# A change to a kernel

A Trainium2 kernel in raw Bass. Each change is traced through the code before it is run; then its result is given, and at the end why.

## The inputs

The reference program's inputs, by name, type and shape:

~~~text
x: float32 [6250, 64]
src: int32 [200000]
dst: int32 [200000]
edge_attr_64: float32 [200000, 64]
L0_gnn_Wl1: float32 [64, 64]
L0_gnn_bl1: float32 [64]
L0_gnn_Wr1: float32 [64, 64]
L0_gnn_br1: float32 [64]
L0_gnn_We1: float32 [64, 64]
L0_gnn_att1: float32 [64]
L0_gnn_bo1: float32 [64]
L0_gnn_Wl2: float32 [64, 64]
L0_gnn_bl2: float32 [64]
L0_gnn_Wr2: float32 [64, 64]
L0_gnn_br2: float32 [64]
L0_gnn_We2: float32 [64, 64]
L0_gnn_att2: float32 [64]
L0_gnn_bo2: float32 [64]
L0_gnn_Wskip: float32 [64, 64]
L0_gnn_bskip: float32 [64]
L1_gnn_eps: float32 []
L1_gnn_W1: float32 [64, 64]
L1_gnn_b1: float32 [64]
L1_gnn_W2: float32 [64, 64]
L1_gnn_b2: float32 [64]
L1_gnn_gamma: float32 [64]
L1_gnn_beta: float32 [64]
L2_gnn_qk_w: float32 [64, 64]
L2_gnn_qk_b: float32 [64]
L2_gnn_v_w: float32 [64, 64]
L2_gnn_v_b: float32 [64]
L2_gnn_o_w: float32 [64, 64]
L2_gnn_o_b: float32 [64]
L2_gnn_ln_g: float32 [64]
L2_gnn_ln_b: float32 [64]
L3_gnn_W1: float32 [64, 128]
L3_gnn_b1: float32 [128]
L3_gnn_W2: float32 [128, 64]
L3_gnn_b2: float32 [64]
~~~

## The kernel

This version passes the check below. Parts that the changes do not touch are left out, as marked.

~~~python
import concourse.bass as bass
from concourse import mybir
from contextlib import ExitStack
import numpy as np
F32 = mybir.dt.float32
BF16 = mybir.dt.bfloat16
I32 = mybir.dt.int32
I16 = mybir.dt.int16
ALU = mybir.AluOpType
ACT = mybir.ActivationFunctionType
AX = mybir.AxisListType
P = 128
N = 6250
D = 64
E = 200000
NT = -(-N // P)
NP = NT * P
GE = 512
GC = GE // P
# ... lines 20 to 22 left out
NGP = NGC * P
TB = 7
RING = 8
DRAIN = 5
HB = 2 * NT
HALF = P // 2
VCOLS = -(-(NG * NT + 2 * RING + DRAIN) // P)
VTAB = VCOLS * P
IDLE = HB - 1
CT = 4
NQ = EP // (CT * P)
WD = 32
WB = 8
PACK = 1024
NW = NP // WD
NWC = -(-NW // P)
NWP = NWC * P
NCC = -(-CT * NQ // P)
# ... lines 41 to 49 stand in the diff
        self.nc, self.ctx = nc, ctx
    def sb(self, name, shape, dt=F32, ctx=None):
        return (ctx or self.ctx).enter_context(self.nc.sbuf_tensor(name, shape, dt))
    def ps(self, name, shape, dt=F32, ctx=None):
        return (ctx or self.ctx).enter_context(self.nc.psum_tensor(name, shape, dt))
    def sem(self, name):
        self.sems.append(self.held.enter_context(self.nc.semaphore(name)))
        return self.sems[-1]
def phase(build_phase):
    def phased(nc, k, *args, **kw):
        k.held, k.sems = ExitStack(), []
        build_phase(nc, k, *args, **kw)
        with nc.Block() as block:
            @block.gpsimd
            def _(pool):
                for sem in k.sems:
                    pool.sem_clear(sem)
# ... lines 67 to 71 left out
def load_nodes(nc, k, x_d, x_sb, ident, identb, iota_node, ones):
    s_x, s_z, s_pool = k.sem("x_loaded"), k.sem("x_zeroed"), k.sem("const_made")
    full = N // P
    with nc.Block() as block:
        @block.vector
        def _(dve):
            dve.memset(x_sb[:], 0.0).then_inc(s_z, 1)
            dve.memset(ones[:], 1.0)
        @block.sync
        def _(sp):
            sp.wait_ge(s_z, 1)
            sp.dma_start(x_sb[:, 0:full, :], x_d[0:full * P, :].rearrange("(t p) f -> p t f", p=P)).then_inc(s_x, 16)
            sp.dma_start(x_sb[0:N - full * P, full, :], x_d[full * P:N, :]).then_inc(s_x, 16)
            sp.wait_ge(s_x, 32)
        @block.gpsimd
        def _(pool):
            pool.memset(ident[:], 0.0).then_inc(s_pool, 1)
# ... lines 89 to 103 left out
def layer_norm(nc, k, tag, src, dst, tmp, st, relu_in=False, relu_out=False, add_to=None):
    s_var, s_sd = k.sem(tag + "_var"), k.sem(tag + "_sd")
    mean, var, sd, rs = (st[:, j, :] for j in range(4))
    with nc.Block() as block:
        @block.vector
        def _(dve):
# ... lines 110 to 122 left out
            dve.tensor_scalar(var[:, 0:NT], var[:, 0:NT], 1.0 / D, EPS, ALU.mult, ALU.add).then_inc(s_var, 1)
# ... lines 124 to 135 left out
        def _(act):
            act.wait_ge(s_var, 1)
            act.activation(sd[:, 0:NT], var[:, 0:NT], ACT.Sqrt).then_inc(s_sd, 1)
@phase
def linear(nc, k, tag, h, w_d, width, out, ident):
    s_w, s_one = k.sem(tag + "_w"), k.sem(tag + "_one")
    s_stage, s_tr, s_ht, s_mm = (k.sem(tag + x) for x in ("_staged", "_turned", "_ht", "_mm"))
    s_out = k.sem(tag + "_out")
    with ExitStack() as own:
# ... lines 145 to 147 left out
        turned = k.ps(tag + "_tp", [P, 1024], F32, own)
        made = k.ps(tag + "_mp", [P, 1024], F32, own)
        block = own.enter_context(nc.Block())
        @block.sync
        def _(sp):
            sp.dma_start(w_sb[:], w_d).then_inc(s_w, 16)
        @block.vector
        def _(dve):
            dve.memset(ht[D:D + 1, :], 1.0).then_inc(s_one, 1)
            with dve.Fori(0, NT // TB) as i:
                dve.tensor_copy(stage[:], h[:, bass.ds(i * TB, TB), :]).then_inc(s_stage, 1)
                dve.wait_ge(s_mm, i + 1)
                dve.tensor_copy(out[:, bass.ds(i * TB, TB), 0:width],
                                made[:, 0:TB * P].rearrange("p (t f) -> p t f", f=P)[:, :, 0:width]).then_inc(s_out, 1)
        @block.tensor
        def _(pe):
            pe.wait_ge(s_w, 16)
            pe.wait_ge(s_one, 1)
            with pe.Fori(0, NT // TB) as i:
                pe.wait_ge(s_stage, i + 1)
                pe.nop(nofuse=True)
                for j in range(TB):
                    last = pe.transpose(turned[0:D, j * P:(j + 1) * P], stage[:, j, :], ident[:])
                last.then_inc(s_tr, 1)
                pe.wait_ge(s_ht, i + 1)
                for j in range(TB):
                    last = pe.matmul(made[:, j * P:j * P + width], ht[:, j * P:(j + 1) * P], w_sb[:],
                                     start=True, stop=True)
                last.then_inc(s_mm, 1)
        @block.scalar
        def _(act):
            with act.Fori(0, NT // TB) as i:
                act.wait_ge(s_tr, i + 1)
                act.activation(ht[0:D, :], turned[0:D, 0:TB * P], ACT.Copy).then_inc(s_ht, 1)
@phase
def visit_list(nc, k, dstr_d, dst16_d, code_d, turns_sb, scr_d, ident):
    s_in, s_pad, s_16, s_mm, s_rt, s_bc = (k.sem("vl_" + x) for x in ("in", "pad", "i16", "minmax", "round", "bcast"))
    s_code, s_tr, s_c, s_out, s_io = (k.sem("vl_" + x) for x in ("code", "turned", "codei", "stored", "iota"))
    full = NG // P
    with ExitStack() as own:
        sb = lambda n, s, d=F32: k.sb("vl_" + n, s, d, own)
# ... lines 189 to 200 left out
        step = sb("step", [P, NGP])
# ... lines 202 to 211 left out
        block = own.enter_context(nc.Block())
        @block.sync
        def _(sp):
            sp.wait_ge(s_pad, 1)
            rows = dstr_d.rearrange("(g e) -> g e", e=GE)
            sp.dma_start(dst[:, 0:full, :], rows[0:full * P, :].rearrange("(a p) e -> p a e", p=P)).then_inc(s_in, 16)
            sp.dma_start(dst[0:NG - full * P, full, :], rows[full * P:NG, :]).then_inc(s_in, 16)
            sp.wait_ge(s_16, 1)
            rows16 = dst16_d.rearrange("(g e) -> g e", e=GE)
            sp.dma_start(rows16[0:full * P, :].rearrange("(a p) e -> p a e", p=P), dst16[:, 0:full, :]).then_inc(s_out, 16)
            sp.dma_start(rows16[full * P:NG, :], dst16[0:NG - full * P, full, :]).then_inc(s_out, 16)
# ... lines 223 to 229 left out
            sp.dma_start(code_d[0:lo].rearrange("(a b) -> a b", b=P), code_i[:, 0, :]).then_inc(s_out, 16)
            sp.dma_start(code_d[lo:VTAB].rearrange("(a b) -> a b", b=P), code_i[0:VCOLS - P, 1, :]).then_inc(s_out, 16)
            sp.wait_ge(s_out, 64)
        @block.gpsimd
        def _(pool):
            pool.iota(rank[:], [[P, VCOLS]], base=0, channel_multiplier=1,
                      allow_small_or_imprecise_dtypes=True).then_inc(s_io, 1)
        @block.vector
        def _(dve):
# ... lines 239 to 290 left out
            with dve.Fori(0, cols) as j:
                dve.tensor_scalar(junk[:], ends[:], rank[:, bass.ds(j, 1)], 0.0, ALU.is_le, ALU.add,
                                  accum_out=grp[:, bass.ds(j, 1)])
                dve.drain()
                dve.scalar_tensor_tensor(junk[:], starts[:], rank[:, bass.ds(j, 1)], step[:], ALU.is_le, ALU.mult,
                                         accum_out=off[:, bass.ds(j, 1)])
# ... lines 297 to 313 left out
        def _(pe):
            pe.wait_ge(s_code, 1)
            pe.transpose(tp[:, 0, :], grp[:, 0:P], ident[:])
            pe.transpose(tp[0:VCOLS - P, 1, :], grp[:, P:VCOLS], ident[:]).then_inc(s_tr, 1)
def split3(dve, src, parts, rest):
    dve.tensor_copy(parts(0), src)
    dve.drain()
    dve.tensor_tensor(rest, src, parts(0), ALU.subtract)
    dve.drain()
    dve.tensor_copy(parts(1), rest)
    dve.drain()
    dve.tensor_tensor(rest, rest, parts(1), ALU.subtract)
    dve.drain()
# ... lines 327 to 360 stand in the diff
    s_set, s_tab, s_w = k.sem(tag + "_set"), k.sem(tag + "_tab"), k.sem(tag + "_wts")
    def count(name, step, visit_delay):
        return step - visit_delay + delay[name] + 1 + FREE
    with ExitStack() as own:
# ... lines 365 to 389 stand in the diff
        aps = [k.ps(f"{tag}_aps{j}", [P, 512], F32, own) for j in range(2)]
        block = own.enter_context(nc.Block())
        @block.sync
        def _(sp):
            sp.dma_start(codes[:], code_d.rearrange("(a b) -> a b", a=1)).then_inc(s_tab, 16)
            sp.dma_start(we[:], we_d).then_inc(s_w, 16)
            sp.dma_start(att[:], att_d).then_inc(s_w, 16)
            sp.wait_ge(s_tab, 16)
# ... lines 398 to 403 stand in the diff
                    step = i * RING + u
                    if u % 2 == 0:
                        sp.reg_load(pair, words[0:1, bass.ds(i * (RING // 2) + u // 2, 1)])
                    sp.reg_alu(group, pair, CODE.bit_length() - 1 + 16 * (u % 2), ALU.logical_shift_right)
# ... lines 408 to 447 stand in the diff
            dve.wait_ge(s_set, 3)
            dve.wait_ge(s_tab, 16)
# ... lines 450 to 456 stand in the diff
            with dve.Fori(0, turns) as i:
                tiles = [dve.snap(r, min_val=0, max_val=IDLE) for r in carry]
                for u in range(RING):
                    step = i * RING + u
                    if u % 2 == 0:
                        dve.reg_load(pair, words[0:1, bass.ds(i * (RING // 2) + u // 2, 1)])
                    else:
                        dve.reg_alu(pair, pair, 16, ALU.logical_shift_right)
# ... lines 465 to 514 stand in the diff
            turns = act.value_load(turns_sb[0:1, 0:1], min_val=1, max_val=VTAB // RING)
# ... lines 516 to 525 stand in the diff
                    j = (u - 3) % 2
                    act.wait_ge(s["turned"], count("turned", step, 3))
                    act.wait_ge(s["sum"], count("sum", step, 5))
                    act.activation(wtsT[:, j, :], tps[j][:], ACT.Copy).then_inc(s["evac"], 1)
        @block.tensor
        def _(pe):
            pe.wait_ge(s_w, 32)
            for n in ("message", "score", "turned", "sum"):
                pe.sem_inc(s[n], FREE)
            pe.sem_inc(s_set, 1)
            pe.wait_ge(s_set, 3)
            turns = pe.value_load(turns_sb[0:1, 0:1], min_val=1, max_val=VTAB // RING)
            with pe.Fori(0, turns) as i:
                for u in range(RING):
                    step = i * RING + u
                    v, j = (u - 1) % RING, (u - 1) % 2
# ... lines 542 to 558 stand in the diff
                    pe.wait_ge(s["top"], count("top", step, 4))
                    for h in range(2):
                        last = pe.matmul(sps[j][:, h * (GE // 2):(h + 1) * (GE // 2)], att[:, h, :], relu[:, j, :],
                                         start=True, stop=True)
                    last.then_inc(s["score"], 1)
                    j = (u - 3) % 2
                    pe.wait_ge(s["weight"], count("weight", step, 3))
                    pe.wait_ge(s["evac"], count("evac", step, 5))
                    for c in range(GC):
                        last = pe.transpose(tps[j][:, c * P:(c + 1) * P], wts[:, j, c * P:(c + 1) * P], ident[:])
                    last.then_inc(s["turned"], 1)
                    j, v = (u - 4) % 2, (u - 4) % RING
                    pe.wait_ge(s["evac"], count("evac", step, 4))
                    pe.wait_ge(s["acc"], count("acc", step, 6))
                    for c in range(GC):
                        last = pe.matmul(aps[j][:, 0:D + 1], wtsT[:, j, c * P:(c + 1) * P], rows[:, v, c, 0:D + 1],
                                         start=(c == 0), stop=(c == GC - 1))
                    last.then_inc(s["sum"], 1)
@phase
def gat_merge(nc, k, tag, acc, top):
    s_diff, s_exp = k.sem(tag + "_merge_diff"), k.sem(tag + "_merge_exp")
    with ExitStack() as own:
        odd = k.sb(tag + "_odd_top", [P, NT], F32, own)
        both = k.sb(tag + "_both_top", [P, NT], F32, own)
        fall = k.sb(tag + "_merge_fall", [P, 2, NT], F32, own)
        wide = acc[:].rearrange("p (t b) f -> p t b f", b=2)
        tops = top[:].rearrange("p (t b) -> p t b", b=2)
        scale = lambda p, j, a: fall[p, j, a:NT].unsqueeze(2).to_broadcast([p.stop - p.start, NT - a, D + 1])
        low, high, every = slice(0, HALF), slice(HALF, P), slice(0, P)
# ... lines 588 to 602 stand in the diff
            dve.tensor_tensor(wide[low, 0:NT - 1, 1, :], wide[low, 0:NT - 1, 1, :], scale(low, 1, 1), ALU.mult)
            dve.tensor_tensor(wide[high, :, 1, :], wide[high, :, 1, :], scale(high, 1, 0), ALU.mult)
            dve.drain()
            dve.tensor_tensor(wide[low, 1:NT, 0, :], wide[low, 1:NT, 0, :], wide[low, 0:NT - 1, 1, :], ALU.add)
            dve.tensor_tensor(wide[high, :, 0, :], wide[high, :, 0, :], wide[high, :, 1, :], ALU.add)
        @block.scalar
        def _(act):
            act.wait_ge(s_diff, 1)
            act.activation(fall[:], fall[:], ACT.Exp).then_inc(s_exp, 1)
def gat_mean(nc, k, acc, out, bias_sb, st, add=None):
    with nc.Block() as block:
        @block.vector
        def _(dve):
            whole = acc[:].rearrange("p (t b) f -> p t b f", b=2)[:, :, 0, :]
            dve.tensor_scalar(st[:, 0, 0:NT], whole[:, :, D], 1e-16, None, ALU.add)
            dve.drain()
            dve.reciprocal(st[:, 1, 0:NT], st[:, 0, 0:NT])
            dve.drain()
            dve.tensor_tensor(out[:], whole[:, :, 0:D], per_node(st[:, 1, :]), ALU.mult)
            dve.drain()
            dve.tensor_tensor(out[:], out[:], bias_sb[:].unsqueeze(1).to_broadcast([P, NT, D]), ALU.add)
            if add is not None:
                dve.drain()
                dve.tensor_tensor(out[:], out[:], add[:], ALU.add)
@phase
def adjacency(nc, k, dstr_d, srcc_d, dstc_d, adj_d, mm_d, wt_d):
    s_in, s_mm, s_rt, s_bc, s_win, s_wt, s_tab = (k.sem("adj_" + x) for x in
                                                  ("in", "mm", "round", "bcast", "win", "wt", "tab"))
    s_cols, s_iota, s_set = k.sem("adj_cols"), k.sem("adj_iota"), k.sem("adj_set")
    s_hot, s_used, s_win_done, s_evac, s_st, s_at = (k.sem("adj_" + x) for x in
                                                     ("hot", "used", "window", "evac", "stored", "tile_free"))
    BIG = 4096.0
    with ExitStack() as own:
        sb = lambda n, s, d=F32: k.sb("adj_" + n, s, d, own)
# ... lines 637 to 648 left out
        with ExitStack() as prep:
# ... lines 650 to 653 left out
            part = pb("part", [P, NQ * CT], I32)
# ... lines 655 to 663 left out
            last = pb("last", [P, NWC])
# ... lines 665 to 668 left out
            def _(sp):
                sp.wait_ge(s_set, 1)
                rows = dstr_d.rearrange("(c e) -> c e", e=P)
                sp.dma_start(dst[:, 0:full, :], rows[0:full * P, :].rearrange("(a p) e -> p a e", p=P)).then_inc(s_in, 16)
                sp.dma_start(dst[0:NQ * CT - full * P, full, :], rows[full * P:NQ * CT, :]).then_inc(s_in, 16)
# ... lines 674 to 687 left out
            def _(pool):
                f = dict(allow_small_or_imprecise_dtypes=True)
                pool.iota(iota_lo[:], [[1, P]], base=0, channel_multiplier=0, **f)
                pool.iota(iota_key[:], [[1, WD * NT]], base=0, channel_multiplier=0, **f)
                pool.iota(up[:], [[1, NQ * CT]], base=1, channel_multiplier=0, **f)
                pool.iota(wlo[:], [[WD * P, NWC]], base=0, channel_multiplier=WD, **f)
                pool.iota(winbase[:], [[WD * NT, NW + 1]], base=0, channel_multiplier=0, **f)
                pool.drain().then_inc(s_iota, 1)
# ... lines 696 to 749 left out
        block = own.enter_context(nc.Block())
# ... lines 751 to 772 left out
        def _(pe):
# ... lines 774 to 777 left out
            with pe.Fori(0, NW // 2) as i:
                for b in range(2):
# ... lines 780 to 784 left out
                    with pe.Fori(q0, q1):
                        n = pe.snap(turn, min_val=1, max_val=1 << 24)
                        for c in range(CT):
                            pe.wait_ge(s_hot, n * CT + (c + 1 - CT))
                            for m, bank in enumerate(banks[b]):
                                last = pe.matmul(bank[:, 0:WB * NT], hot_lo[:, c, :],
# ... lines 791 to 793 left out
                    for bank in banks[b]:
                        last = pe.matmul(bank[:, 0:WB * NT], zero[:, 0:P], zero[:], start=False, stop=True)
                    last.then_inc(s_win_done, 1)
        @block.scalar
        def _(act):
            act.sem_inc(s_evac, 2)
            with act.Fori(0, NT) as t:
                act.wait_ge(s_at, t + 1)
                slot = act.snap(t & 1, min_val=0, max_val=1)
                with act.Fori(0, P // WD // 2) as i:
                    for b in range(2):
                        w = i * 2 + b
                        act.wait_ge(s_win_done, t * (P // WD) + w + 1)
                        for m, bank in enumerate(banks[b]):
                            to = tiles[:, bass.ds(slot, 1), :, bass.ds(w, 1), m * WB:(m + 1) * WB]
                            last = act.activation(to.rearrange("p a h w d -> p (a h) (w d)"),
# ... lines 810 to 812 left out
        def _(sp):
            sp.sem_inc(s_at, 2)
            with sp.Fori(0, NT) as t:
                sp.wait_ge(s_evac, t * (P // WD) + (P // WD + 2))
                slot = sp.snap(t & 1, min_val=0, max_val=1)
                sp.dma_start(adj_d[bass.ds(t, 1), :, :].rearrange("a p f -> (a p) f"),
                             tiles[:, bass.ds(slot, 1), :, :, :].rearrange("p a h w d -> p (a h w d)")).then_inc(s_st, 16)
                sp.wait_ge(s_st, t * 16 + 16)
                sp.sem_inc(s_at, 1)
@phase
def propagate(nc, k, tag, adj_d, parts, out, deg):
# ... lines 824 to 826 left out
    s_mm, s_st, s_out, s_use = (k.sem(tag + x) for x in ("_mm", "_staged", "_out", "_used"))
    W = 3 * D + 1
    with ExitStack() as own:
# ... lines 830 to 833 left out
        block = own.enter_context(nc.Block())
        @block.sync
        def _(sp):
            with sp.Fori(0, NT) as t:
                for c in range(NPC):
                    sp.wait_ge(s_use, t * NPC + (c + 1))
                    sp.dma_start(adj[:, c, :], adj_d[bass.ds(t, 1), :, c * PIECE * P:(c + 1) * PIECE * P]).then_inc(s_in[c], 16)
        @block.tensor
        def _(pe):
            pe.sem_inc(s_use, NPC)
            def tile(t, b):
                pe.wait_ge(s_st, t + 1)
                for c in range(NPC):
                    pe.wait_ge(s_in[c], t * 16 + 16)
                    for j in range(PIECE):
                        hi = c * PIECE + j
                        last = pe.matmul(banks[b][:, 0:W], adj[:, c, j * P:(j + 1) * P], parts[:, hi, :],
# ... lines 851 to 857 left out
        def _(act):
            act.sem_inc(s_st, 2)
            def tile(t, b):
                act.wait_ge(s_use, t * NPC + 2 * NPC)
                act.wait_ge(s_out, t + 1)
                act.activation(stage[:, b, :], banks[b][:, 0:W], ACT.Copy).then_inc(s_st, 1)
            with act.Fori(0, NT // 2) as i:
                for b in range(2):
                    tile(i * 2 + b, b)
            tile(NT - 1, 0)
# ... lines 868 to 882 left out
def to_parts(nc, k, tag, src, parts, scale=None):
    with ExitStack() as own:
        rest = k.sb(tag + "_rest", [P, NT, D], F32, own)
        block = own.enter_context(nc.Block())
        @block.vector
        def _(dve):
            if scale is not None:
                dve.tensor_tensor(src[:], src[:], per_node(scale), ALU.mult)
                dve.drain()
            dve.memset(parts[:, :, 3 * D:3 * D + 1], 1.0)
            split3(dve, src[:], lambda j: parts[:, :, j * D:(j + 1) * D], rest[:])
@phase
def mlp(nc, k, tag, h, wa_d, hid, wb_d, bias_row, out, ident):
    s_w, s_one, s_stage, s_tr, s_ht, s_m1, s_h2, s_mm = (k.sem(tag + x) for x in (
        "_w", "_one", "_staged", "_turned", "_ht", "_first", "_hidden", "_mm"))
# ... lines 898 to 906 left out
        turned = k.ps(tag + "_tp", [P, 1024], F32, own)
        hidden = k.ps(tag + "_hp", [P, 1024], F32, own)
        made = k.ps(tag + "_mp", [P, 512], F32, own)
        block = own.enter_context(nc.Block())
        @block.sync
        def _(sp):
            sp.dma_start(wa[:], wa_d).then_inc(s_w, 16)
            sp.dma_start(wb[:], wb_d).then_inc(s_w, 16)
        @block.vector
        def _(dve):
            dve.memset(ht[D:D + 1, :], 1.0)
            if bias_row:
                dve.memset(h2[hid:hid + 1, :], 1.0)
            dve.drain().then_inc(s_one, 1)
            with dve.Fori(0, NT // TB) as i:
                dve.tensor_copy(stage[:], h[:, bass.ds(i * TB, TB), :]).then_inc(s_stage, 1)
                dve.wait_ge(s_mm, i + 1)
                dve.nop(nofuse=True)
                dve.tensor_copy(out[:, bass.ds(i * TB, TB), 0:D],
                                made[:, 0:TB * D].rearrange("p (t f) -> p t f", f=D))
                dve.drain()
# ... lines 928 to 946 left out
        def _(act):
            with act.Fori(0, NT // TB) as i:
                act.wait_ge(s_tr, i + 1)
                act.activation(ht[0:D, :], turned[0:D, 0:nodes], ACT.Copy).then_inc(s_ht, 1)
                act.wait_ge(s_m1, i + 1)
                act.activation(h2[0:hid, :], hidden[0:hid, 0:nodes], ACT.Relu).then_inc(s_h2, 1)
@phase
def batch_norm(nc, k, z, h, x, ones, gb_d):
    s_g, s_sq, s_mm, s_var, s_sd, s_row, s_bp = (k.sem("bn_" + n) for n in
                                                 ("gb", "sq", "sums", "var", "sd", "row", "bcast"))
    lastp = N - (NT - 1) * P
    with ExitStack() as own:
        sb = lambda n, s: k.sb("bn_" + n, s, F32, own)
# ... lines 960 to 967 left out
        block = own.enter_context(nc.Block())
        wide = lambda v: v.unsqueeze(1).to_broadcast([P, NT, D])
        @block.sync
        def _(sp):
            sp.dma_start(gb[:], gb_d.rearrange("(o a) b -> o a b", o=1)).then_inc(s_g, 16)
# ... lines 973 to 1012 left out
        def _(pe):
            for j in range(2):
                pe.wait_ge(s_sq, j + 1)
                pe.matmul(tot[:, 64 * j:64 * j + D], ones[:], sums[:, j, :], start=True, stop=True).then_inc(s_mm, 1)
            pe.wait_ge(s_row, 1)
            pe.matmul(bp[:, 0:2 * D], ones[0:1, :], row[:].rearrange("o a f -> o (a f)"), start=True, stop=True).then_inc(s_bp, 1)
        @block.scalar
        def _(act):
            act.wait_ge(s_var, 1)
            act.activation(st[:, 1, :], st[:, 0, :], ACT.Sqrt).then_inc(s_sd, 1)
@phase
def attention(nc, k, adj_d, qkv, out, identb):
# ... lines 1025 to 1032 left out
    s_set, s_tr, s_qt = k.sem("at_set"), k.sem("at_turned"), k.sem("at_qt")
    s_in = [k.sem(f"at_in{j}") for j in range(2)]
    s_q, s_s, s_e, s_w, s_sum, s_out = (k.sem("at_" + n) for n in ("query", "score", "exp", "weight", "sum", "out"))
    with ExitStack() as own:
# ... lines 1037 to 1039 left out
        with ExitStack() as prep:
            split = k.sb("at_split", [P, NT, 3, D], BF16, prep)
            stage = k.sb("at_stage", [P, 5, P], BF16, prep)
            turned = k.ps("at_turned", [P, 5, P], BF16, prep)
# ... lines 1044 to 1065 left out
            def _(pe):
                with pe.Fori(0, NT) as t:
                    pe.wait_ge(s_set, t + 1)
                    pe.nop(nofuse=True)
                    for j in range(5):
                        last = pe.transpose(turned[:, j, :], stage[:, j, :], identb[:])
                    last.then_inc(s_tr, 1)
# ... lines 1073 to 1077 left out
        sps = [k.ps(f"at_s{j}", [P, 512], F32, own) for j in range(4)]
        ops = [k.ps(f"at_o{j}", [P, 512], F32, own) for j in range(2)]
        block = own.enter_context(nc.Block())
        @block.sync
        def _(sp):
            def tile(t, n, b):
                sp.wait_ge(s_out, t + 1)
                sp.dma_start(adj[:, b, :], adj_d[bass.ds(t, 1), :, :].rearrange("a p f -> (a p) f")).then_inc(s_in[b], 16)
            with sp.Fori(0, NT // 2) as i:
                for b in range(2):
                    tile(i * 2 + b, i, b)
            tile(NT - 1, NT // 2, 0)
        @block.tensor
        def _(pe):
            pe.sem_inc(s_sum, FREE)
            def tile(t, b):
                pe.wait_ge(s_q, t + 1)
                pe.wait_ge(s_out, t + 1)
                def total(j):
                    a, z = quads[j]
                    pe.wait_ge(s_w, t * NQD + (j + 1 + FREE))
                    for c in range(a, z):
                        last = pe.matmul(ops[b][:, 0:D + 1], wt[:, j % 4, (c - a) * P:(c - a + 1) * P], v1[:, c, :],
                                         start=(c == 0), stop=(c == NT - 1))
                    last.then_inc(s_sum, 1)
                for j, (a, z) in enumerate(quads):
                    pe.wait_ge(s_e, t * NQD + (back(j) + 1 + FREE))
                    for c in range(a, z):
# ... lines 1106 to 1108 left out
                        last = pe.matmul(to, src[:, 0, c, :], query[:, b, 0, :], start=False, stop=True)
                    last.then_inc(s_s, 1)
# ... lines 1111 to 1119 left out
        def _(act):
            act.sem_inc(s_e, FREE)
            def tile(t, b):
                for j, (a, z) in enumerate(quads):
                    act.wait_ge(s_s, t * NQD + (j + 1))
                    act.wait_ge(s_w, t * NQD + (back(j) + 1 + FREE))
                    act.activation(ex[:, j % 4, 0:(z - a) * P], sps[j % 4][:, 0:(z - a) * P], ACT.Exp,
                                   scale=1.0 / 8.0).then_inc(s_e, 1)
# ... lines 1128 to 1132 left out
        def _(dve):
            dve.sem_inc(s_w, FREE)
            dve.sem_inc(s_out, 2)
            dve.tensor_copy(query[:, 0, :, :], ask[:, 0, :, :]).then_inc(s_q, 1)
            def tile(t, n, b, more):
                if more:
                    dve.tensor_copy(query[:, 1 - b, :, :], ask[:, bass.ds(t + 1, 1), :, :].rearrange("p a c n -> p (a c) n")).then_inc(s_q, 1)
                dve.wait_ge(s_in[b], n * 16 + 16)
                for j, (a, z) in enumerate(quads):
# ... lines 1142 to 1147 left out
                    dve.tensor_tensor(wt[:, j % 4, 0:w], e, adj[:, b, a * P:z * P], ALU.mult).then_inc(s_w, 1)
# ... lines 1149 to 1153 left out
                dve.tensor_scalar(out[:, bass.ds(t, 1), :].rearrange("p a f -> p (a f)"), ops[b][:, 0:D], den[:, 1:2],
                                  None, ALU.mult).then_inc(s_out, 1)
# ... lines 1156 to 1159 left out
def add_wide(nc, k, x, y, scale=None, shift=None, relu=False):
    with nc.Block() as block:
        @block.vector
        def _(dve):
            if scale is not None:
                dve.tensor_tensor(y[:], y[:], scale[:].unsqueeze(1).to_broadcast([P, NT, D]), ALU.mult)
                dve.drain()
                dve.tensor_tensor(y[:], y[:], shift[:].unsqueeze(1).to_broadcast([P, NT, D]), ALU.add)
                dve.drain()
            dve.tensor_tensor(x[:], x[:], y[:], ALU.add)
# ... lines 1170 to 1172 left out
        def _(dve):
            dve.tensor_scalar(eps_sb[:], eps_sb[:], 1.0, None, ALU.add)
            dve.drain()
            dve.scalar_tensor_tensor(z[:], h[:], eps_sb[:, 0:1], z[:], ALU.mult, ALU.add)
@phase
def degree_scale(nc, k, deg, dinv):
    s_d, s_r = k.sem("deg_plus"), k.sem("deg_root")
    with nc.Block() as block:
        @block.vector
        def _(dve):
            dve.tensor_scalar(deg[:, 0:NT], deg[:, 0:NT], 1.0, None, ALU.add).then_inc(s_d, 1)
            dve.wait_ge(s_r, 1)
            dve.reciprocal(dinv[:, 0:NT], dinv[:, 0:NT])
        @block.scalar
        def _(act):
            act.wait_ge(s_d, 1)
            act.activation(dinv[:, 0:NT], deg[:, 0:NT], ACT.Sqrt).then_inc(s_r, 1)
def gcn_output(nc, k, z, y, dinv, bias=None, x=None):
    with nc.Block() as block:
        @block.vector
        def _(dve):
            dve.tensor_tensor(z[:], z[:], y[:], ALU.add)
            dve.drain()
            dve.tensor_tensor(z[:], z[:], per_node(dinv), ALU.mult)
            if bias is not None:
                dve.drain()
                dve.tensor_tensor(z[:], z[:], bias[:].unsqueeze(1).to_broadcast([P, NT, D]), ALU.add)
                dve.drain()
                dve.tensor_tensor(x[:], x[:], z[:], ALU.add)
STAGE = "full"
def build(nc, ins, out_d, stage):
    ctx = ExitStack()
    with ctx:
# ... lines 1206 to 1211 stand in the diff
        mm_d = dram("chunk_scr", (2 * NCC * P,), F32)
        wt_d = dram("window_scr", (NWP,), I32)
        adj_d = dram("adj_scr", (NT, P, NT * P), BF16)
        node = lambda n, c, w=D, d=F32: k.sb(n, [P, NT, w], d, c)
        x = node("x_sb", ctx)
        h = node("h_sb", ctx)
        ident = k.sb("ident", [P, P])
        ones = k.sb("ones", [P, P])
        identb = k.sb("identb", [P, P], BF16)
        iota_node = k.sb("iota_node", [P, HB])
        turns = k.sb("turns", [P, 1], I32)
        stats = k.sb("stats", [P, 4, NT + 1])
        vec = {n: k.sb("v_" + n, [P, D]) for n in ("bo1", "bo2", "ln_g", "ln_b", "gcn_b2")}
        eps_sb = k.sb("v_eps", [P, 1])
        load_nodes(nc, k, ins["x"], x, ident, identb, iota_node, ones)
        load_vectors(nc, k, ins, vec, eps_sb)
        visit_list(nc, k, ins["dst_row"], dst16_d, code_d, turns, scr_d, ident)
        adjacency(nc, k, ins["dst_row"], ins["src_c"], ins["dst_c"], adj_d, mm_d, wt_d)
        def norm(tag, src, dst, **kw):
            with ExitStack() as own:
                layer_norm(nc, k, tag, src, dst, node(tag + "_tmp", own), stats, **kw)
        norm("ln0", x, h, relu_out=True)
        with ExitStack() as lay:
            g = node("g_sb", lay)
# ... lines 1236 to 1250 stand in the diff
                    else:
                        with ExitStack() as own:
                            skip = node("skip", own)
                            linear(nc, k, "skip", h, ins["wskip"], D, skip, ident)
                            gat_mean(nc, k, acc, g, vec["bo2"], stats, skip)
                if n == 1:
                    if stage == "gat1":
                        return store_nodes(nc, k, g, out_d)
                    norm("in1", g, g, relu_in=True)
                else:
                    norm("in2", g, g, relu_in=True, add_to=x)
# ... lines 1262 to 1264 left out
        parts = node("parts", ctx, 3 * D + 1, BF16)
        z = node("z_sb", ctx)
# ... lines 1267 to 1299 left out
        def _(dve):
            dve.tensor_tensor(out[:], a[:, :, 0:D], h[:], ALU.add)
@phase
def load_vectors(nc, k, ins, vec, eps_sb):
    s = k.sem("vectors_in")
    with nc.Block() as block:
        @block.sync
        def _(sp):
            for n, v in vec.items():
                sp.dma_start(v[:], ins[n].to_broadcast([P, D])).then_inc(s, 16)
            sp.dma_start(eps_sb[:], ins["eps"].to_broadcast([P, 1])).then_inc(s, 16)
            sp.wait_ge(s, 16 * (len(vec) + 1))
@phase
def store_nodes(nc, k, x, out_d):
    s = k.sem("stored")
# ... lines 1315 to 1317 left out
        def _(sp):
            sp.dma_start(out_d[0:full * P, :].rearrange("(t p) f -> p t f", p=P), x[:, 0:full, :]).then_inc(s, 16)
            sp.dma_start(out_d[full * P:N, :], x[0:N - full * P, full, :]).then_inc(s, 16)
            sp.wait_ge(s, 32)
def lay_out(i):
# ... lines 1323 to 1332 left out
    for n in (1, 2):
# ... lines 1334 to 1336 left out
        we = np.zeros((P, P), np.float32)
# ... lines 1338 to 1340 left out
        att = np.zeros((2, D, 2, P), np.float32)
# ... lines 1342 to 1359 left out
def kernel(**inputs):
# ... lines 1361 to 1364 left out
    ins = {n: nc.dram_tensor(f"in_{n}", v.shape, mybir.dt.from_np(v.dtype), kind="ExternalInput").ap()
# ... lines 1366 to 1370 left out
~~~

## The check

Each version is built for the chip and then run in the instruction-level simulator with its race detector on. The run must end, and the outputs must be finite and agree with the reference within bounds. A version can fail by a data race, a semaphore race, a deadlock, NaN or inf, wrong values, a read of memory that it has not written, or a refusal by the build. The simulator fills memory that was never written with NaN and refuses most reads of bytes that still belong to an earlier tile.

## Change 1, to the kernel above

~~~diff
--- before.py
+++ after.py
@@ -41,9 +41,11 @@
 CODE = 128
 BIAS = 1 << 15
 FREE = 16
-ROW = D + 2 + 3 * D // 2
-MASK = -1.0e30
-FLOOR = -1.0e29
+ROW = D
+XR = 3 * D
+LOADS = 5
+FAR = 1.0e30
+CEIL = 1.0e29
 EPS = 1.0e-5
 class Kit:
     def __init__(self, nc, ctx):
@@ -327,34 +329,37 @@
     dve.tensor_copy(parts(2), rest)
     dve.drain()
 @phase
-def gat_tables(nc, k, tag, xlr, xr3, rows_d):
-    s_row, s_out = k.sem(tag + "_rows"), k.sem(tag + "_rows_out")
+def gat_tables(nc, k, tag, xlr, rows_d, xr_d):
+    s_row, s_xr, s_out = k.sem(tag + "_rows"), k.sem(tag + "_xr"), k.sem(tag + "_rows_out")
     with ExitStack() as own:
         rows = k.sb(tag + "_rows_sb", [P, NT, ROW], F32, own)
         rest = k.sb(tag + "_rest", [P, NT, D], F32, own)
+        xr3 = k.sb(tag + "_xr3", [P, NT, 3, D], BF16, own)
+        none = k.sb(tag + "_none", [HALF, XR], BF16, own)
         block = own.enter_context(nc.Block())
-        parts = rows[:, :, D + 2:ROW].bitcast(BF16)
-        @block.vector
-        def _(dve):
-            dve.memset(xr3[:], 0.0)
-            dve.memset(rows[:], 0.0)
-            dve.drain()
-            dve.memset(rows[:, :, D:D + 1], 1.0)
-            dve.tensor_copy(rows[:, :, 0:D], xlr[:, :, 0:D])
-            split3(dve, xlr[:, :, 0:D], lambda j: parts[:, :, j * D:(j + 1) * D], rest[:])
+        @block.vector
+        def _(dve):
+            dve.memset(none[:], 0.0)
+            dve.tensor_copy(rows[:], xlr[:, :, 0:D])
             dve.drain().then_inc(s_row, 1)
-            split3(dve, xlr[:, :, D:2 * D], lambda j: xr3[:, 0:NT, j, :], rest[:])
+            split3(dve, xlr[:, :, D:2 * D], lambda j: xr3[:, :, j, :], rest[:])
+            dve.drain().then_inc(s_xr, 1)
         @block.sync
         def _(sp):
             sp.wait_ge(s_row, 1)
             sp.dma_start(rows_d.rearrange("(t p) f -> p t f", p=P), rows[:]).then_inc(s_out, 16)
-            sp.wait_ge(s_out, 16)
-@phase
-def gat_edges(nc, k, tag, ea_d, src_d, dst16_d, code_d, rows_d, we_d, att_d, xr3, acc, top, ident, identb,
+            sp.dma_start(xr_d[HB:HB + 1, :, :].rearrange("b p f -> (b p) f"), none[:]).then_inc(s_out, 16)
+            sp.wait_ge(s_xr, 1)
+            for j in range(2):
+                sp.dma_start(xr_d[0:HB, :, :].rearrange("(t b) p f -> b p t f", b=2)[j],
+                             xr3[HALF * j:HALF * (j + 1), :, :, :].rearrange("p t q f -> p t (q f)")).then_inc(s_out, 16)
+            sp.wait_ge(s_out, 64)
+@phase
+def gat_edges(nc, k, tag, ea_d, src_d, dst16_d, code_d, rows_d, xr_d, we_d, att_d, acc, top, ident,
               iota_node, turns_sb):
-    names = ("masked", "message", "relu", "score", "top", "weight", "turned", "evac", "sum", "acc")
+    names = ("masked", "message", "fifth", "relu", "score", "top", "weight", "turned", "evac", "sum", "acc")
     s = {n: k.sem(f"{tag}_{n}") for n in names}
-    delay = {"masked": 0, "message": 1, "relu": 1, "score": 2, "top": 2, "weight": 2, "turned": 3,
+    delay = {"masked": 0, "message": 1, "fifth": 1, "relu": 1, "score": 2, "top": 2, "weight": 2, "turned": 3,
              "evac": 3, "sum": 4, "acc": 5}
     s_ld = [k.sem(f"{tag}_in{j}") for j in range(RING)]
     s_g = [k.ctx.enter_context(nc.semaphore(f"{tag}_rows{j}")) for j in range(RING)]
@@ -365,25 +370,23 @@
         sb = lambda n, sh, d=F32: k.sb(f"{tag}_{n}", sh, d, own)
         codes = sb("codes", [1, VTAB], I16)
         idx = sb("idx", [P, RING, GC], I32)
-        rows = sb("rows", [P, RING, GC, ROW])
+        rows = sb("rows", [P, RING, GC, D + 1])
         dstb = sb("dstb", [P, RING, GE], I16)
         ea = sb("ea", [P, RING, GE // 2])
         hit = sb("hit", [P, 2, GE], BF16)
         miss = sb("miss", [P, 4, GE], BF16)
-        xr = sb("xr", [P, 2, 3, D], BF16)
+        xr = sb("xr", [P, RING, XR], BF16)
         relu = sb("relu", [P, 2, GE // 2])
         masked = sb("masked", [P, 2, GE])
         wts = sb("weights", [P, 2, GE])
         wtsT = sb("weightsT", [P, 2, GE])
         gmax = sb("gmax", [P, 2])
         newtop = sb("newtop", [P, 2])
-        negtop = sb("negtop", [P, 2])
         fall = sb("fall", [P, 2])
         shrink = sb("shrink", [P, 4])
         words = codes[:].bitcast(I32)
         we = sb("we", [P, P])
         att = sb("att", [P, 2, P])
-        half = lambda t, j, c: t[64 * (c // 2):64 * (c // 2) + 64, j]
         mps = [k.ps(f"{tag}_mps{j}", [P, 512], F32, own) for j in range(2)]
         sps = [k.ps(f"{tag}_sps{j}", [P, 512], F32, own) for j in range(2)]
         tps = [k.ps(f"{tag}_tps{j}", [P, 512], F32, own) for j in range(2)]
@@ -398,6 +401,7 @@
             sp.wait_ge(s_set, 3)
             group = sp.alloc_register(tag + "_group")
             pair = sp.alloc_register(tag + "_sp_pair")
+            half = [sp.alloc_register(f"{tag}_half{j}") for j in range(2)]
             turns = sp.value_load(turns_sb[0:1, 0:1], min_val=1, max_val=VTAB // RING)
             with sp.Fori(0, turns) as i:
                 for u in range(RING):
@@ -408,40 +412,52 @@
                     sp.reg_add(group, group, BIAS // CODE)
                     sp.reg_alu(group, group, 2 * BIAS // CODE - 1, ALU.bitwise_and)
                     g = sp.snap(group, min_val=0, max_val=NG - 1)
+                    sp.reg_alu(half[1], pair, 16 * (u % 2), ALU.logical_shift_right)
+                    sp.reg_alu(half[1], half[1], CODE - 1, ALU.bitwise_and)
+                    sp.reg_add(half[0], half[1], 1)
+                    sp.reg_alu(half[0], half[0], CODE - 2, ALU.bitwise_and)
+                    sp.reg_alu(half[1], half[1], CODE - 2, ALU.bitwise_and)
+                    sp.reg_add(half[1], half[1], 1)
+                    blocks = [sp.snap(half[0], min_val=0, max_val=HB), sp.snap(half[1], min_val=1, max_val=HB - 1)]
                     sp.wait_ge(s["sum"], count("sum", step, RING))
                     sp.dma_start(idx[:, u, :], src_d[bass.ds(g, 1), :, :]).then_inc(s_ld[u], 16)
                     sp.dma_start(dstb[:, u, :], dst16_d[bass.ds(g, 1), :].to_broadcast([P, GE])).then_inc(s_ld[u], 16)
                     sp.dma_start(ea[:, u, :], ea_d[bass.ds(g, 1), :, :]).then_inc(s_ld[u], 16)
+                    for j in range(2):
+                        sp.dma_start(xr[HALF * j:HALF * (j + 1), u, :],
+                                     xr_d[bass.ds(blocks[j], 1), :, :]).then_inc(s_ld[u], 16)
         @block.gpsimd
         def _(pool):
             turns = pool.value_load(turns_sb[0:1, 0:1], min_val=1, max_val=VTAB // RING)
             pool.wait_ge(s_set, 3)
             with pool.Fori(0, turns) as i:
                 for u in range(RING):
-                    pool.wait_ge(s_ld[u], i * 48 + 48)
+                    pool.wait_ge(s_ld[u], i * (16 * LOADS) + 16 * LOADS)
                     pool.nop(nofuse=True)
                     for c in range(GC):
-                        pool.indirect_dma_start(rows[:, u, c, :], None, rows_d,
+                        pool.indirect_dma_start(rows[:, u, c, 0:ROW], None, rows_d,
                                                 bass.IndirectOffsetOnAxis(ap=idx[:, u, c:c + 1], axis=0)
                                                 ).then_inc(s_g[u], 16)
         @block.vector
         def _(dve):
-            dve.memset(rows[:], 0.0)
+            dve.memset(rows[:], 1.0)
             dve.memset(hit[:], 0.0)
             dve.memset(xr[:], 0.0)
             dve.memset(miss[:], 0.0)
             dve.memset(relu[:], 0.0)
             dve.memset(ea[:], 0.0)
-            dve.memset(masked[:], MASK)
+            dve.memset(masked[:], FAR)
             dve.memset(wts[:], 0.0)
             dve.memset(wtsT[:], 0.0)
-            dve.memset(negtop[:], 0.0)
+            dve.memset(newtop[:], 0.0)
             dve.memset(fall[:], 0.0)
             dve.memset(shrink[:], 0.0)
             dve.memset(acc[:], 0.0)
-            dve.memset(top[:], FLOOR)
+            dve.memset(top[:], CEIL)
             for bank in aps:
                 dve.memset(bank[:, 0:D + 1], 0.0)
+            dve.wait_ge(s_w, 32)
+            dve.tensor_scalar(att[:], att[:], -1.0, None, ALU.mult)
             dve.drain().then_inc(s_set, 1)
             for n in ("masked", "relu", "top", "acc"):
                 dve.sem_inc(s[n], FREE)
@@ -450,7 +466,6 @@
             turns = dve.value_load(turns_sb[0:1, 0:1], min_val=1, max_val=VTAB // RING)
             carry = [dve.alloc_register(f"{tag}_t{j}") for j in range(DRAIN)]
             fresh = [dve.alloc_register(f"{tag}_f{j}") for j in range(RING)]
-            side = [dve.alloc_register(f"{tag}_h{j}") for j in range(2)]
             pair = dve.alloc_register(tag + "_dve_pair")
             for r in carry:
                 dve.reg_mov(r, IDLE)
@@ -465,50 +480,42 @@
                     dve.reg_alu(fresh[u], pair, CODE - 1, ALU.bitwise_and)
                     tiles.append(dve.snap(fresh[u], min_val=0, max_val=IDLE))
                     t = tiles[-1]
-                    dve.reg_alu(side[0], t, 1, ALU.logical_shift_right)
-                    dve.reg_add(side[1], t, 1)
-                    dve.reg_alu(side[1], side[1], 1, ALU.logical_shift_right)
-                    upper = dve.snap(side[0], min_val=0, max_val=NT - 1)
-                    lower = dve.snap(side[1], min_val=0, max_val=NT)
                     tm, ta = tiles[-3], tiles[-6]
                     node = iota_node[:, bass.ds(t, 1)]
-                    dve.wait_ge(s_ld[u], i * 48 + 48)
+                    dve.wait_ge(s_ld[u], i * (16 * LOADS) + 16 * LOADS)
                     dve.wait_ge(s_g[u], i * (16 * GC) + 16 * GC)
                     dve.wait_ge(s["message"], count("message", step, 2))
-                    dve.tensor_copy(xr[0:HALF, u % 2, :, :],
-                                    xr3[0:HALF, bass.ds(lower, 1), :, :].rearrange("p a q f -> p (a q) f"))
-                    dve.tensor_copy(xr[HALF:P, u % 2, :, :],
-                                    xr3[HALF:P, bass.ds(upper, 1), :, :].rearrange("p a q f -> p (a q) f"))
+                    dve.wait_ge(s["score"], count("score", step, 4))
+                    dve.nop(nofuse=True)
                     dve.tensor_scalar(hit[:, u % 2, :], dstb[:, u, :], node, None, ALU.is_equal)
-                    dve.tensor_scalar(miss[:, u % 4, :], dstb[:, u, :], node, MASK, ALU.not_equal, ALU.mult
+                    dve.tensor_scalar(miss[:, u % 4, :], dstb[:, u, :], node, FAR, ALU.not_equal, ALU.mult
                                       ).then_inc(s["masked"], 1)
                     dve.wait_ge(s["message"], count("message", step, 1))
-                    dve.tensor_copy(relu[:, (u - 1) % 2, :], mps[(u - 1) % 2][:, 0:GE // 2])
+                    dve.wait_ge(s["fifth"], count("fifth", step, 1))
+                    dve.nop(nofuse=True)
+                    j = (u - 1) % 2
+                    dve.tensor_tensor(relu[:, j, :], mps[j][:, 0:GE // 2], relu[:, j, :], ALU.max).then_inc(s["relu"], 1)
                     dve.wait_ge(s["score"], count("score", step, 2))
                     dve.wait_ge(s["weight"], count("weight", step, 4))
                     dve.nop(nofuse=True)
                     j = (u - 2) % 2
-                    dve.drain()
-                    dve.scalar_tensor_tensor(relu[:, (u - 1) % 2, :], relu[:, (u - 1) % 2, :], 0.2,
-                                             relu[:, (u - 1) % 2, :], ALU.mult, ALU.max).then_inc(s["relu"], 1)
-                    dve.tensor_tensor_reduce(masked[:, j, :], sps[j][:], miss[:, (u - 2) % 4, :], 1.0, FLOOR,
-                                             ALU.add, ALU.max, accum_out=gmax[:, j:j + 1])
+                    dve.tensor_tensor_reduce(masked[:, j, :], sps[j][:], miss[:, (u - 2) % 4, :], 1.0, CEIL,
+                                             ALU.add, ALU.min, accum_out=gmax[:, j:j + 1])
                     dve.wait_ge(s["sum"], count("sum", step, 5))
                     a = acc[:, bass.ds(ta, 1), :].rearrange("p a f -> p (a f)")
                     dve.scalar_tensor_tensor(a, a, shrink[:, (u - 5) % 4:(u - 5) % 4 + 1],
                                              aps[(u - 5) % 2][:, 0:D + 1], ALU.mult, ALU.add).then_inc(s["acc"], 1)
                     dve.drain()
-                    dve.tensor_tensor(newtop[:, j:j + 1], top[:, bass.ds(tm, 1)], gmax[:, j:j + 1], ALU.max)
+                    dve.tensor_tensor(newtop[:, j:j + 1], top[:, bass.ds(tm, 1)], gmax[:, j:j + 1], ALU.min)
                     dve.drain()
-                    dve.tensor_scalar(negtop[:, j:j + 1], newtop[:, j:j + 1], -1.0, None, ALU.mult)
-                    dve.tensor_tensor(fall[:, j:j + 1], top[:, bass.ds(tm, 1)], newtop[:, j:j + 1], ALU.subtract)
-                    dve.drain().then_inc(s["top"], 1)
+                    dve.tensor_tensor(fall[:, j:j + 1], newtop[:, j:j + 1], top[:, bass.ds(tm, 1)], ALU.subtract
+                                      ).then_inc(s["top"], 1)
                     dve.tensor_copy(top[:, bass.ds(tm, 1)], newtop[:, j:j + 1])
                 for r, t in zip(carry, tiles[-DRAIN:]):
                     dve.reg_mov(r, t)
         @block.scalar
         def _(act):
-            for n in ("weight", "evac"):
+            for n in ("fifth", "weight", "evac"):
                 act.sem_inc(s[n], FREE)
             act.sem_inc(s_set, 1)
             act.wait_ge(s_set, 3)
@@ -516,10 +523,14 @@
             with act.Fori(0, turns) as i:
                 for u in range(RING):
                     step = i * RING + u
+                    j = (u - 1) % 2
+                    act.wait_ge(s["message"], count("message", step, 1))
+                    act.wait_ge(s["score"], count("score", step, 3))
+                    act.activation(relu[:, j, :], mps[j][:, 0:GE // 2], ACT.Copy, scale=0.2).then_inc(s["fifth"], 1)
                     j = (u - 2) % 2
                     act.wait_ge(s["top"], count("top", step, 2))
                     act.wait_ge(s["turned"], count("turned", step, 4))
-                    act.activation(wts[:, j, :], masked[:, j, :], ACT.Exp, bias=negtop[:, j:j + 1])
+                    act.activation(wts[:, j, :], masked[:, j, :], ACT.Exp, bias=newtop[:, j:j + 1], scale=-1.0)
                     act.wait_ge(s["acc"], count("acc", step, 6))
                     act.activation(shrink[:, (u - 2) % 4:(u - 2) % 4 + 1], fall[:, j:j + 1], ACT.Exp)
                     act.drain().then_inc(s["weight"], 1)
@@ -542,17 +553,13 @@
                     pe.wait_ge(s["masked"], count("masked", step, 1))
                     pe.wait_ge(s["relu"], count("relu", step, 3))
                     pe.matmul(mps[j][:, 0:GE // 2], we[:], ea[:, v, :], start=True, stop=False)
-                    for h in range(2):
-                        for q in range(3):
-                            pe.matmul(mps[j][64 * h:64 * h + 64, 0:GE // 2],
-                                      xr[:, j, q, :],
+                    for q in range(3):
+                        for h in range(2):
+                            pe.matmul(mps[j][64 * h:64 * h + 64, 0:GE // 2], xr[:, v, q * D:(q + 1) * D],
                                       hit[:, j, h * (GE // 2):(h + 1) * (GE // 2)], start=False, stop=False)
-                    for c in range(GC):
-                        part = rows[:, v, c, D + 2:ROW].bitcast(BF16)
-                        for q in range(3):
-                            last = pe.matmul(mps[j][64 * (c // 2):64 * (c // 2) + 64, P * (c % 2):P * (c % 2) + P],
-                                             part[:, q * D:(q + 1) * D], identb[:], start=False,
-                                             stop=(c % 2 == 1 and q == 2))
+                    for c in (0, 2, 1, 3):
+                        last = pe.matmul(mps[j][64 * (c // 2):64 * (c // 2) + 64, P * (c % 2):P * (c % 2) + P],
+                                         rows[:, v, c, 0:D], ident[:], start=False, stop=(c % 2 == 1))
                     last.then_inc(s["message"], 1)
                     j = (u - 2) % 2
                     pe.wait_ge(s["relu"], count("relu", step, 2))
@@ -588,15 +595,15 @@
         block = own.enter_context(nc.Block())
         @block.vector
         def _(dve):
-            dve.memset(odd[:], FLOOR)
+            dve.memset(odd[:], CEIL)
             dve.drain()
             dve.tensor_copy(odd[low, 1:NT], tops[low, 0:NT - 1, 1])
             dve.tensor_copy(odd[high, :], tops[high, :, 1])
             dve.drain()
-            dve.tensor_tensor(both[:], tops[:, :, 0], odd[:], ALU.max)
-            dve.drain()
-            dve.tensor_tensor(fall[:, 0, :], tops[:, :, 0], both[:], ALU.subtract)
-            dve.tensor_tensor(fall[:, 1, :], odd[:], both[:], ALU.subtract)
+            dve.tensor_tensor(both[:], tops[:, :, 0], odd[:], ALU.min)
+            dve.drain()
+            dve.tensor_tensor(fall[:, 0, :], both[:], tops[:, :, 0], ALU.subtract)
+            dve.tensor_tensor(fall[:, 1, :], both[:], odd[:], ALU.subtract)
             dve.drain().then_inc(s_diff, 1)
             dve.wait_ge(s_exp, 1)
             dve.tensor_tensor(wide[:, :, 0, :], wide[:, :, 0, :], scale(every, 0, 0), ALU.mult)
@@ -1206,6 +1213,7 @@
         k = Kit(nc, ctx)
         dram = lambda n, s, d: nc.dram_tensor(n, s, d).ap()
         rows_d = dram("rows_scr", (NP, ROW), F32)
+        xr_d = dram("xr_scr", (HB + 1, HALF, XR), BF16)
         dst16_d = dram("dst16_scr", (EP,), I16)
         code_d = dram("code_scr", (VTAB,), I16)
         scr_d = dram("table_scr", (2 * NGP,), F32)
@@ -1236,15 +1244,14 @@
             for n in (1, 2):
                 tag = f"gat{n}"
                 with ExitStack() as edges:
-                    xr3 = k.sb(tag + "_xr3", [P, NT + 1, 3, D], BF16, edges)
                     with ExitStack() as own:
                         xlr = node(tag + "_xlr", own, 2 * D)
                         linear(nc, k, tag + "_lin", h if n == 1 else g, ins[f"wlr{n}"], 2 * D, xlr, ident)
-                        gat_tables(nc, k, tag + "_tab", xlr, xr3, rows_d)
+                        gat_tables(nc, k, tag + "_tab", xlr, rows_d, xr_d)
                     acc = k.sb(tag + "_acc", [P, HB, D + 1], F32, edges)
                     top = k.sb(tag + "_top", [P, HB], F32, edges)
                     gat_edges(nc, k, tag, ins["ea"], ins["src_g"], dst16_d.rearrange("(g e) -> g e", e=GE), code_d,
-                              rows_d, ins[f"we{n}"], ins[f"att{n}"], xr3, acc, top, ident, identb, iota_node, turns)
+                              rows_d, xr_d, ins[f"we{n}"], ins[f"att{n}"], acc, top, ident, iota_node, turns)
                     gat_merge(nc, k, tag, acc, top)
                     if n == 1:
                         gat_mean(nc, k, acc, g, vec["bo1"], stats)
~~~

### Trace

1. The diff, in order.
- Constants: ROW becomes 64, XR is 192, LOADS is 5; MASK/FLOOR become FAR=1e30/CEIL=1e29.
- gat_tables: rows hold 64 floats, xr3 becomes local, `none` is new, and xr_d in DRAM receives blocks.
- gat_edges names: semaphore "fifth", delay 1.
- Buffers: rows [P,8,4,65], xr ring of 8, negtop and the lambda `half` gone.
- SP: registers `half`, two more loads per step on s_ld[u].
- Pool: wait 80 per trip, gather into columns 0:64.
- DVE setup: `dve.memset(rows[:], 1.0)`, masked FAR, top CEIL, att negated.
- DVE loop: xr copies gone, relu max, min-reduce, newtop/fall with fewer drains.
- ACT: "fifth" reads mps and writes relu; Exp uses scale -1.
- PE: xr from slot v, one fp32 matmul per c.
- gat_merge: min instead of max. build: xr_d replaces xr3.

2. gat_tables. Is everything landed before the next phase? s_out receives rows, none and two xr stores, 4×16=64, and SP waits 64. `none` and rows precede `dve.drain().then_inc(s_row, 1)`; xr3 precedes s_xr. Block 98 is HALF×192, written from none [64,192]; blocks 0..97 come from both halves of 49 tiles. All of xr_d has a writer. Closed.

3. SP block numbers. t=0: half[1]=0, half[0]=(0+1)&126=0, then half[1]=1. t=1: half[0]=2, half[1]=1. t=97: half[0]=98, the zero block, half[1]=97. These agree with the removed lower=(t+1)>>1 and upper=t>>1. The 16*(u%2) shift picks the proper word half. The pair register is reloaded only on even u and not modified by the half arithmetic.

4. Ring reuse of xr. SP waits sum count(step,8)=step+13, the PE trip step-4. The visit in that slot was read by the message matmuls at trip step-7, earlier in PE's stream. At step 7 the wait is 20, so PE trip 0, which reads slot 7 as visit -1, is over. Before PE reads a loaded xr, DVE has waited 80 on s_ld[u] and raised masked, which PE awaits. Since 80 is the full total of five loads of one slot, and the next round cannot issue before consumption, partial counts do no harm. Closed.

5. relu and mps. ACT waits message step+17 and score step+16. The latter is PE trip step-1, which read relu for visit step-3 in the same slot. DVE waits fifth step+17 before reading the same mps bank, so ACT and DVE do not overlap there, which the Trainium skill's PSUM page would call a collision. PE waits relu step+15, DVE trip step-2, before rewriting mps[j]; that relu increment follows fifth. Closed.

6. Does the new chain cycle? In trip s, PE's message needs DVE trip s-1 at most; ACT fifth needs that message and score of s-1; DVE relu needs fifth of s; PE score of s needs relu of s-1; DVE top needs score of s; ACT weight needs top of s. PE turned needs weight of s-1; ACT evac needs turned of s. No edge points forward. Closed.

7. newtop and fall. newtop is drained before fall reads it, and top is incremented on fall's completion. ACT's former reads of slot j end before DVE passes weight count(step,4)=step+15. The copy into top follows fall's read in the strict FIFO of VectorE; that is write after read, not the stale read the skill's Vector page warns of. The drain in the next trip precedes the next read of top.

8. Operands and signs. relu max has one PSUM input. att is negated after `dve.wait_ge(s_w, 32)` and before s_set; PE awaits s_set 3. sps holds -score, a miss adds 1e30, min gives -max, and Exp(-masked+newtop) is exp(score-max). fall=newtop-top is at most 0. The message matmuls follow one start=True over all 128 partitions and 256 columns. Rows shrink from 20736 to 8320 bytes per partition, and xr grows to 3072; space falls.

9. The count column. Previously rows_d column 64 carried 1.0 by memset; now the gather writes only 0:64, so column 64 relies on `dve.memset(rows[:], 1.0)`. Real visits are served. Question: what do the visits -1 and -2, before the first load, contribute now that every column is 1?

10. Trip 0 by hand. PE scores visit -2 from relu[0], which is zero, so sps[0]=0. DVE awaits score 17, then reduces with miss[(0-2)%4]=miss[2], which is `dve.memset(miss[:], 0.0)`, not FAR. masked[:,0]=0, overwriting the initial FAR. gmax=min(1e29,0)=0; tm is IDLE, newtop=0. ACT awaits top 17 and writes wts[:,0]=exp(0)=1 for all 512 edges. shrink[2]=exp(-1e29)=0.

11. Trip 1: PE transposes these ones and ACT copies them to wtsT[:,0]. Trip 2: PE sums visit -2 with v=(2-4)%8=6. rows slot 6 is first loaded at step 6, after sum 19, so it still holds 1.0. Four chunks of 128 give aps[0]=512 in all 65 columns. Trip 3: ta is still IDLE from carry, and acc[:,97,:]=0·shrink+512. Under the former memset of 0.0 this product was zero.

12. Visit -1 likewise: miss[3]=0, rows slot 7 ones, ea and xr zero, so message 1, relu 1, a finite score common to all edges. It adds another weighted 512 at trip 4. Visits -3 and -4 use zero wts/wtsT and add nothing.

13. Is tile 97 a harmless dump? IDLE=HB-1=97. Its low partitions take block 98, absent, but the high ones take block 97: nodes 6208..6271, of which 6208..6249 are real. gat_merge executes `wide[high, :, 0, :] + wide[high, :, 1, :]`, which for t=48 adds acc[97] into those nodes. top[97] was lowered to 0 or below by the same visits, so the merge does not scale the extra part away except where true scores are well above 0. Where it is not scaled away, gat_mean then divides by a count inflated by several hundred. Both sides are finite: there the mean is pulled toward 1.

14. Weighing. Orderings, counts and operands closed. The pollution of acc tile 97 depends on no schedule and occurs in both GAT layers; where the merge does not scale it away, up to 42 nodes get hundreds of phantom edges against their own few dozen (200000/6250 is about 32). Later graph layers spread it. The forecast is finite but wrong output.

Verdict before the run: it gives wrong values (chance of passing: 7 in 100).

### Result

The version failed with a data race.

~~~text
RaceCondition: Single-core race (core 0)
WRITE(gat1_top) without proper synchronization with prior op READ(gat1_top) which is DVE instruction #5017, but this WRITE is only synchronized with DVE instructions through #5016.
Prior Instruction I-1779 : DVE TensorTensor out=[dt.float32@gat1_fall_set:[[2, 128], [1, 1]]] in=[dt.float32@gat1_newtop_set:[[2, 128], [1, 1]], dt.float32@gat1_top_set:R[DVE_tmp_1776][[98, 128], [1, 1]]] op=AluOpType.subtract  update:S[gat1_top]++1
Current Instruction I-1780 : DVE TensorCopy out=[dt.float32@gat1_top_set:R[DVE_tmp_1776][[98, 128], [1, 1]]] in=[dt.float32@gat1_newtop_set:[[2, 128], [1, 1]]] 
~~~

## Trying a fix

The message names DVE #5017, the subtract that reads `gat1_top` and writes `gat1_fall`, and the TensorCopy into `gat1_top` right behind it; the copy is synchronized only through #5016. The change replaced `dve.drain().then_inc(s["top"], 1)` by an increment on the subtract itself, so nothing makes the copy wait for that read. Step 7 relied on FIFO order, which the check does not accept as completion. A repair must finish the subtract before the copy: the drain returns at that place and carries `top`, releasing ACT only after `fall` is complete. No other printed slip of this kind was found. Steps 10 to 13 give a possible second fault: with `rows` all 1.0, visits -2 and -1 carry weight. Starting `miss` at FAR makes those weights zero and keeps the count column.

~~~diff
--- before.py
+++ after.py
@@ -444,5 +444,5 @@
             dve.memset(hit[:], 0.0)
             dve.memset(xr[:], 0.0)
-            dve.memset(miss[:], 0.0)
+            dve.memset(miss[:], FAR)
             dve.memset(relu[:], 0.0)
             dve.memset(ea[:], 0.0)
@@ -509,6 +509,6 @@
                     dve.tensor_tensor(newtop[:, j:j + 1], top[:, bass.ds(tm, 1)], gmax[:, j:j + 1], ALU.min)
                     dve.drain()
-                    dve.tensor_tensor(fall[:, j:j + 1], newtop[:, j:j + 1], top[:, bass.ds(tm, 1)], ALU.subtract
-                                      ).then_inc(s["top"], 1)
+                    dve.tensor_tensor(fall[:, j:j + 1], newtop[:, j:j + 1], top[:, bass.ds(tm, 1)], ALU.subtract)
+                    dve.drain().then_inc(s["top"], 1)
                     dve.tensor_copy(top[:, bass.ds(tm, 1)], newtop[:, j:j + 1])
                 for r, t in zip(carry, tiles[-DRAIN:]):
~~~

The drain separates the read of `top` from its overwrite, and one increment per trip keeps every count. For visits -2 and -1, masked is about 1e30 and newtop stays 1e29, so Exp gives 0, fall is 0, shrink is 1, and acc[97] stays zero. No space is added. The remaining risk is a further race or value fault hidden behind this one, since the run stopped early; the other orderings retraced are closed, so a pass is likely. Chance of passing: 84 in 100.

The patched version passed the check.

The run confirms that the drain between the subtract and the copy cures the fault for the check; the patched version was not run on a chip. The `miss` hunk was not tested alone, so the run does not show that the check needed it. Given up is the release of `top` directly on the subtract. A plain `dve.drain()` before the copy, with the increment left on the subtract, would order the same pair.

## Why change 1 failed

By the message's rule, this copy's write, which follows the subtract's read of the same bytes of `gat1_top` on the same engine, needs explicit ordering. The drain before the subtract covers only earlier instructions, and ACT and PE wait on `s["top"]`, not DVE. Before the change the removed drain stood between the two.

A chip is likely unharmed: the Trainium skill's VectorE page measures a stale read after a write, whereas this is a one-column read followed by a write. This is inference; not run.

On a chip. Only the checker objects to this; by the code and the pages no harm to the result on a chip follows (not run).

The trace in hindsight. Step 7 went wrong: "The copy into top follows fall's read in the strict FIFO of VectorE". It reached the exact pair and closed it by queue order, without asking what wait or drain the checker would see. Change 1 itself shows the removed `dve.drain().then_inc(s["top"], 1)` between these two instructions. Step 14 carries the slip on with "Orderings, counts and operands closed.": the ordering of this pair was open.

Steps 9 to 13 forecast wrong values from `dve.memset(rows[:], 1.0)` and the zero `miss` slots. The recount of visit -2 still gives 512 in `acc[:, 97, :]` for the failing version, and `dve.memset(miss[:], FAR)` takes that term away in the patched version. What was not shown is that the check would reject the output, as step 14 and the verdict forecast: the extra terms on those 42 nodes were not carried through to the output and compared with the bounds. The first run stopped at the race and the second had both hunks, so neither shows whether the extra terms would have failed.

To carry over. When a drain is removed, or replaced by an increment on the compute instruction before it, take the instructions that it covered. Check the later ones on the same VectorE queue, up to the next drain or a wait on their completion, for a write to what they read or write and for a read of what they write. Under this checker queue order does not close such a pair.
